# Vector-engine schedule inside a unit: placement of the embedding split and of the diagonal expansion for the next unit

A Trainium2 kernel in raw Bass, reviewed for correctness before it was run.

## The reference

~~~python
import numpy as np
import jax
import jax.numpy as jnp
def _softmax(x, axis=-1):
    return jax.nn.softmax(x, axis=axis)
def _gelu(x):
    return jax.nn.gelu(x, approximate=True)
def _silu(x):
    return jax.nn.silu(x)
def _sigmoid(x):
    return jax.nn.sigmoid(x)
def _layernorm(x, axis=-1, eps=1e-05):
    m = jnp.mean(x, axis=axis, keepdims=True)
    v = jnp.var(x, axis=axis, keepdims=True)
    return (x - m) / jnp.sqrt(v + eps)
def _scatter_add(tgt, idx, src, axis=0):
    return tgt.at[idx].add(src)
def _segment_sum(src, seg, n):
    return jax.ops.segment_sum(src, seg, n)
kernel_name = 'mk_dlrm_tower_d1_rec_r8_34af9f'
def setup_inputs(seed: int=0):
    np.random.seed(seed)
    _w = jnp.asarray
    def _rec_inputs():
        import jax
        import jax.numpy as jnp
        _tk = jax.random.key(seed)
        dense_ctx = jax.random.normal(jax.random.fold_in(_tk, 190), (512, 16), jnp.float32)
        ids = jnp.stack([jax.random.randint(jax.random.fold_in(_tk, 200 + f), (512,), 0, v, jnp.int32) for f, v in enumerate([125000, 1000, 125000, 1000, 125000, 1000, 12500, 1000, 1250, 125000, 1000, 1000, 12500, 1250, 1000, 1000, 1250, 1000, 125000, 12500, 125000, 1000, 1250, 125000])], axis=1)
        tbl_0 = 0.05 * jax.random.normal(jax.random.fold_in(_tk, 500 + 0), (125000, 16), jnp.float32)
        tbl_1 = 0.05 * jax.random.normal(jax.random.fold_in(_tk, 500 + 1), (1000, 16), jnp.float32)
        tbl_2 = 0.05 * jax.random.normal(jax.random.fold_in(_tk, 500 + 2), (125000, 16), jnp.float32)
        tbl_3 = 0.05 * jax.random.normal(jax.random.fold_in(_tk, 500 + 3), (1000, 16), jnp.float32)
        tbl_4 = 0.05 * jax.random.normal(jax.random.fold_in(_tk, 500 + 4), (125000, 16), jnp.float32)
        tbl_5 = 0.05 * jax.random.normal(jax.random.fold_in(_tk, 500 + 5), (1000, 16), jnp.float32)
        tbl_6 = 0.05 * jax.random.normal(jax.random.fold_in(_tk, 500 + 6), (12500, 16), jnp.float32)
        tbl_7 = 0.05 * jax.random.normal(jax.random.fold_in(_tk, 500 + 7), (1000, 16), jnp.float32)
        tbl_8 = 0.05 * jax.random.normal(jax.random.fold_in(_tk, 500 + 8), (1250, 16), jnp.float32)
        tbl_9 = 0.05 * jax.random.normal(jax.random.fold_in(_tk, 500 + 9), (125000, 16), jnp.float32)
        tbl_10 = 0.05 * jax.random.normal(jax.random.fold_in(_tk, 500 + 10), (1000, 16), jnp.float32)
        tbl_11 = 0.05 * jax.random.normal(jax.random.fold_in(_tk, 500 + 11), (1000, 16), jnp.float32)
        tbl_12 = 0.05 * jax.random.normal(jax.random.fold_in(_tk, 500 + 12), (12500, 16), jnp.float32)
        tbl_13 = 0.05 * jax.random.normal(jax.random.fold_in(_tk, 500 + 13), (1250, 16), jnp.float32)
        tbl_14 = 0.05 * jax.random.normal(jax.random.fold_in(_tk, 500 + 14), (1000, 16), jnp.float32)
        tbl_15 = 0.05 * jax.random.normal(jax.random.fold_in(_tk, 500 + 15), (1000, 16), jnp.float32)
        tbl_16 = 0.05 * jax.random.normal(jax.random.fold_in(_tk, 500 + 16), (1250, 16), jnp.float32)
        tbl_17 = 0.05 * jax.random.normal(jax.random.fold_in(_tk, 500 + 17), (1000, 16), jnp.float32)
        tbl_18 = 0.05 * jax.random.normal(jax.random.fold_in(_tk, 500 + 18), (125000, 16), jnp.float32)
        tbl_19 = 0.05 * jax.random.normal(jax.random.fold_in(_tk, 500 + 19), (12500, 16), jnp.float32)
        tbl_20 = 0.05 * jax.random.normal(jax.random.fold_in(_tk, 500 + 20), (125000, 16), jnp.float32)
        tbl_21 = 0.05 * jax.random.normal(jax.random.fold_in(_tk, 500 + 21), (1000, 16), jnp.float32)
        tbl_22 = 0.05 * jax.random.normal(jax.random.fold_in(_tk, 500 + 22), (1250, 16), jnp.float32)
        tbl_23 = 0.05 * jax.random.normal(jax.random.fold_in(_tk, 500 + 23), (125000, 16), jnp.float32)
        _rk = jax.random.fold_in(_tk, 7)
        W_top1 = 0.0693375 * jax.random.normal(jax.random.fold_in(_tk, 801), (208, 512), jnp.float32)
        W_top2 = 0.0441942 * jax.random.normal(jax.random.fold_in(_tk, 802), (512, 256), jnp.float32)
        W_top3 = 0.0625 * jax.random.normal(jax.random.fold_in(_tk, 803), (256, 1), jnp.float32)
        b_top1 = jnp.zeros((512,), jnp.float32)
        b_top2 = jnp.zeros((256,), jnp.float32)
        return (dense_ctx, ids, tbl_0, tbl_1, tbl_2, tbl_3, tbl_4, tbl_5, tbl_6, tbl_7, tbl_8, tbl_9, tbl_10, tbl_11, tbl_12, tbl_13, tbl_14, tbl_15, tbl_16, tbl_17, tbl_18, tbl_19, tbl_20, tbl_21, tbl_22, tbl_23, W_top1, b_top1, W_top2, b_top2, W_top3)
    dense_ctx, ids, tbl_0, tbl_1, tbl_2, tbl_3, tbl_4, tbl_5, tbl_6, tbl_7, tbl_8, tbl_9, tbl_10, tbl_11, tbl_12, tbl_13, tbl_14, tbl_15, tbl_16, tbl_17, tbl_18, tbl_19, tbl_20, tbl_21, tbl_22, tbl_23, W_top1, b_top1, W_top2, b_top2, W_top3 = _rec_inputs()
    def _L0_rec_setup():
        import jax, jax.numpy as jnp
        import numpy as np
        B, F, D = (512, 24, 16)
        LAYER_SIZES = [64, 64, 64]
        def _cin_forward(X0, Ws):
            F_ = X0.shape[1]
            Xk = X0
            outs = []
            for W in Ws:
                H_prev = Xk.shape[1]
                Wr = W.reshape(F_, H_prev, W.shape[1])
                Xk = jnp.einsum('bfd,bhd,fho->bod', X0, Xk, Wr)
                outs.append(Xk.sum(axis=2))
            return jnp.concatenate(outs, axis=1)
        key = jax.random.key(seed)
        k0, k1, k2, k3 = jax.random.split(key, 4)
        X0 = jax.random.normal(k0, (B, F, D), dtype=jnp.float32)
        prev = F
        Ws = []
        for k, h in zip((k1, k2, k3), LAYER_SIZES):
            Ws.append(jax.random.normal(k, (prev * F, h), dtype=jnp.float32) * 0.01)
            prev = h
        return {'X0': X0, 'W0': Ws[0], 'W1': Ws[1], 'W2': Ws[2]}
    _L0_rec_all = _L0_rec_setup()
    _L0_rec_in = {k: v for k, v in _L0_rec_all.items() if k in ('W0', 'W1', 'W2')}
    del _L0_rec_all
    return {'dense_ctx': dense_ctx, 'ids': ids, 'tbl_0': tbl_0, 'tbl_1': tbl_1, 'tbl_2': tbl_2, 'tbl_3': tbl_3, 'tbl_4': tbl_4, 'tbl_5': tbl_5, 'tbl_6': tbl_6, 'tbl_7': tbl_7, 'tbl_8': tbl_8, 'tbl_9': tbl_9, 'tbl_10': tbl_10, 'tbl_11': tbl_11, 'tbl_12': tbl_12, 'tbl_13': tbl_13, 'tbl_14': tbl_14, 'tbl_15': tbl_15, 'tbl_16': tbl_16, 'tbl_17': tbl_17, 'tbl_18': tbl_18, 'tbl_19': tbl_19, 'tbl_20': tbl_20, 'tbl_21': tbl_21, 'tbl_22': tbl_22, 'tbl_23': tbl_23, 'W_top1': W_top1, 'b_top1': b_top1, 'W_top2': W_top2, 'b_top2': b_top2, 'W_top3': W_top3, 'L0_rec_W0': _L0_rec_in['W0'], 'L0_rec_W1': _L0_rec_in['W1'], 'L0_rec_W2': _L0_rec_in['W2']}
def reference(dense_ctx, ids, tbl_0, tbl_1, tbl_2, tbl_3, tbl_4, tbl_5, tbl_6, tbl_7, tbl_8, tbl_9, tbl_10, tbl_11, tbl_12, tbl_13, tbl_14, tbl_15, tbl_16, tbl_17, tbl_18, tbl_19, tbl_20, tbl_21, tbl_22, tbl_23, W_top1, b_top1, W_top2, b_top2, W_top3, L0_rec_W0, L0_rec_W1, L0_rec_W2):
    import jax
    import jax.numpy as jnp
    def _L0_rec_ref(X0, W0, W1, W2):
        import jax, jax.numpy as jnp
        import numpy as np
        B, F, D = (512, 24, 16)
        LAYER_SIZES = [64, 64, 64]
        def _cin_forward(X0, Ws):
            F_ = X0.shape[1]
            Xk = X0
            outs = []
            for W in Ws:
                H_prev = Xk.shape[1]
                Wr = W.reshape(F_, H_prev, W.shape[1])
                Xk = jnp.einsum('bfd,bhd,fho->bod', X0, Xk, Wr)
                outs.append(Xk.sum(axis=2))
            return jnp.concatenate(outs, axis=1)
        return _cin_forward(X0, (W0, W1, W2))
    e = jnp.stack([tbl_0[ids[:, 0]], tbl_1[ids[:, 1]], tbl_2[ids[:, 2]], tbl_3[ids[:, 3]], tbl_4[ids[:, 4]], tbl_5[ids[:, 5]], tbl_6[ids[:, 6]], tbl_7[ids[:, 7]], tbl_8[ids[:, 8]], tbl_9[ids[:, 9]], tbl_10[ids[:, 10]], tbl_11[ids[:, 11]], tbl_12[ids[:, 12]], tbl_13[ids[:, 13]], tbl_14[ids[:, 14]], tbl_15[ids[:, 15]], tbl_16[ids[:, 16]], tbl_17[ids[:, 17]], tbl_18[ids[:, 18]], tbl_19[ids[:, 19]], tbl_20[ids[:, 20]], tbl_21[ids[:, 21]], tbl_22[ids[:, 22]], tbl_23[ids[:, 23]]], axis=1)
    z = _L0_rec_ref(e, L0_rec_W0, L0_rec_W1, L0_rec_W2)
    z = z.reshape(z.shape[0], -1)
    h = jnp.concatenate([z, dense_ctx], axis=1)
    h = jnp.maximum(h @ W_top1 + b_top1, 0.0)
    h = jnp.maximum(h @ W_top2 + b_top2, 0.0)
    y = h @ W_top3
    return y
_drawn_inputs = setup_inputs
def setup_inputs(seed=0):
    import zlib
    import numpy as np
    out = dict(_drawn_inputs(seed))
    spreads = {'b_top1': (0.0, 0.1), 'b_top2': (0.0, 0.1)}
    factors = {'tbl_0': 8.0,
     'tbl_1': 8.0,
     'tbl_2': 8.0,
     'tbl_3': 8.0,
     'tbl_4': 8.0,
     'tbl_5': 8.0,
     'tbl_6': 8.0,
     'tbl_7': 8.0,
     'tbl_8': 8.0,
     'tbl_9': 8.0,
     'tbl_10': 8.0,
     'tbl_11': 8.0,
     'tbl_12': 8.0,
     'tbl_13': 8.0,
     'tbl_14': 8.0,
     'tbl_15': 8.0,
     'tbl_16': 8.0,
     'tbl_17': 8.0,
     'tbl_18': 8.0,
     'tbl_19': 8.0,
     'tbl_20': 8.0,
     'tbl_21': 8.0,
     'tbl_22': 8.0,
     'tbl_23': 8.0,
     'L0_rec_W0': 8.0,
     'L0_rec_W1': 8.0,
     'L0_rec_W2': 8.0}
    for name, (base, spread) in spreads.items():
        noise = np.random.default_rng([zlib.crc32(name.encode()), seed]).standard_normal(out[name].shape)
        drawn = base * np.exp(spread * noise) if base else spread * noise
        out[name] = jnp.asarray(drawn.astype(out[name].dtype))
    for name, factor in factors.items():
        out[name] = (out[name] * factor).astype(out[name].dtype)
    return out
~~~

## The kernel before

This version passed the check below.

~~~python
import concourse.bass as bass
from concourse import mybir
from contextlib import ExitStack
import numpy as np
F32 = mybir.dt.float32
BF16 = mybir.dt.bfloat16
I32 = mybir.dt.int32
ALU = mybir.AluOpType
ACT = mybir.ActivationFunctionType
AX = mybir.AxisListType
B, F, D, H = 512, 24, 16, 64
PARTS = 3
UNIT_B = 64
UNITS = B // UNIT_B
GB = 8
GROUPS = UNIT_B // GB
CG = GROUPS // 2
CHUNK = CG * GB * D
POS = 2 * CHUNK
FH = F // 2
TS = 3
DMA_STEPS = ((3, 6), (6, 9), (9, 12))
PAIRS = F * (F + 1) // 2
PT = 3
PR = PAIRS // PT
W0K = 6
W0R = F * F // W0K
GF = (FH + 1) * GB
SPREAD_STEP = 9
RING = 6
PAD_AT = 9
FIRST_LATE = 2
D_CTX, N1, N2 = 16, 512, 256
M1, M2 = N1 // 128, N2 // 128
C_PAIR, C_SPREAD = 0, PAIRS
C_JOIN = C_SPREAD + TS * 128
C_EYE = C_JOIN + F
C_SEL = C_EYE + 64
C_F32 = 128 + GB
BATCHES = ((0, 6), (6, 2))
def dlrm_tower(nc, a, out):
    ctx = ExitStack()
    with ctx:
        def sb(name, shape, dt=F32):
            return ctx.enter_context(nc.sbuf_tensor(name, shape, dt))
        def ps(name, cols=512):
            return ctx.enter_context(nc.psum_tensor(name, [128, cols], F32))
        def sem(name):
            return ctx.enter_context(nc.semaphore(name))
        lookup = sb("lookup_sb", [128, (UNITS + 1) * FH], I32)
        rows = sb("rows", [128, UNITS, FH], I32)
        sel_f32 = sb("sel_f32", [128, C_SEL])
        sel = sb("sel", [128, C_SEL], BF16)
        cf = sb("cf", [128, C_F32])
        fold = sb("fold", [W0R, W0K, PAIRS])
        w0 = sb("w0", [W0R, W0K, H])
        w0p = sb("w0p", [PR, PT, H])
        w1 = sb("w1", [128, FH, H])
        w2 = sb("w2", [128, FH, H])
        wt1a = sb("wt1a", [128, N1])
        wt1b = sb("wt1b", [H + D_CTX, N1])
        wt2 = sb("wt2", [128, M1, N2])
        wt3 = sb("wt3", [128, M2])
        b1 = sb("b1", [128, M1])
        b2 = sb("b2", [128, M2])
        emb = sb("emb", [128, 2, FH * D])
        rest = sb("rest", [128, FH * D])
        xs = sb("xs", [128, D, 64], BF16)
        xt = sb("xt", [128, 2, POS], BF16)
        xf = sb("xf", [F, POS])
        xf_dram = nc.dram_tensor("xf_dram", (2, F, POS), F32, kind="Internal").ap()
        xspread = sb("xspread", [128, FH - TS, POS])
        xdiag = sb("xdiag", [128, 2, GROUPS, F + 1, GB])
        sq = sb("sq", [PR, PT, 2, CHUNK])
        x1 = sb("x1", [128, 2, POS])
        prod = sb("prod", [128, RING, POS])
        x2 = sb("x2", [128, CHUNK])
        x2t = sb("x2t", [128, CG, 128])
        gram = sb("gram", [128, UNITS * FH * UNIT_B])
        z12 = sb("z12", [128, B])
        z3d = sb("z3d", [H + D_CTX, B])
        h1 = sb("h1", [128, M1, B])
        h2 = sb("h2", [128, M2, B])
        y = sb("y", [1, B])
        spread_ps = [ps(f"spread{i}", POS) for i in range(2)]
        x2_ps, x1_ps, pair_ps, misc = ps("x2_ps"), ps("x1_ps"), ps("pair_ps"), ps("misc")
        misc_bf = misc[:, :].bitcast(BF16)
        ids_in, rows_done, sel_in, sel_done, cf_in = (sem(n) for n in (
            "ids_in", "rows_done", "sel_in", "sel_done", "cf_in"))
        w0_in, w1_in, w2_in, top_in, pad_done, ones_done = (sem(n) for n in (
            "w0_in", "w1_in", "w2_in", "top_in", "pad_done", "ones_done"))
        gathered = [sem("gathered_even"), sem("gathered_odd")]
        split_step, split_done = sem("split_step"), sem("split_done")
        w0p_mm, w0p_done = sem("w0p_mm"), sem("w0p_done")
        xt_mm, xt_done = sem("xt_mm"), sem("xt_done")
        xf_mm, xf_done, xf_stored = sem("xf_mm"), sem("xf_done"), sem("xf_stored")
        spread_in = [sem(f"spread_in{i}") for i in range(len(DMA_STEPS))]
        join_mm, xdiag_done = sem("join_mm"), sem("xdiag_done")
        pair_mm, sq_done = sem("pair_mm"), sem("sq_done")
        x1_mm, x1_done, z1_done = sem("x1_mm"), sem("x1_done"), sem("z1_done")
        spread_mm, prod_done, x2_mm, x2_done = sem("spread_mm"), sem("prod_done"), sem("x2_mm"), sem("x2_done")
        x2t_mm, x2t_done = sem("x2t_mm"), sem("x2t_done")
        gram_mm, gram_done = sem("gram_mm"), sem("gram_done")
        z3_mm, z3_half, z3_done, h1_mm, h1_done = sem("z3_mm"), sem("z3_half"), sem("z3_done"), sem("h1_mm"), sem("h1_done")
        h2_mm, h2_done, y_mm, y_done, stored = (sem(n) for n in ("h2_mm", "h2_done", "y_mm", "y_done", "stored"))
        eye_f = cf[:, 0:128]
        block_mask = cf[:, 128:128 + GB]
        spread_halves = [s[:, CHUNK * c:CHUNK * (c + 1)] for s in spread_ps for c in range(2)]
        pair_banks = [pair_ps[:, :]] + [spread_halves[i] for i in (2, 3, 0, 1, 2)]
        first_pairs = [pair_ps[:, :], x2_ps[:, :]] + spread_halves
        h2_banks = (spread_halves[0:M2], (pair_ps, x1_ps))
        y_banks = (spread_halves[2], misc)
        block = ctx.enter_context(nc.Block())
        def all_units(engine, unit):
            unit(0, 0, True, False)
            with engine.Fori(0, (UNITS - 2) // 2) as i:
                for s in range(2):
                    unit(2 * i + 1 + s, 1 - s, False, False)
            unit(UNITS - 1, 1, False, True)
        @block.sync
        def _(sp):
            sp.dma_start(lookup[:, :], a["lookup"][:, :]).then_inc(ids_in, 16)
            sp.dma_start(fold[:, :, :], a["const_fold"].rearrange("(k p) n -> p k n", p=W0R)).then_inc(w0_in, 16)
            sp.dma_start(w0[:, :, :], a["L0_rec_W0"].rearrange("(k p) o -> p k o", p=W0R)).then_inc(w0_in, 16)
            sp.dma_start(cf[:, :], a["const_f32"][:, :]).then_inc(cf_in, 16)
            for w, name, got in ((w1, "L0_rec_W1", w1_in), (w2, "L0_rec_W2", w2_in)):
                by_step = a[name].rearrange("(q t h) o -> q h t o", q=2, t=FH)
                for q in range(2):
                    sp.dma_start(w[H * q:H * q + H, :, :], by_step[q]).then_inc(got, 16)
            def spread(v, half, is_first):
                sp.wait_ge(xf_done, 2 * v + 2)
                sp.dma_start(xf_dram[half], xf[:, :]).then_inc(xf_stored, 16)
                sp.wait_ge(xf_stored, 16 * v + 16)
                for got, (t0, t1) in zip(spread_in, DMA_STEPS):
                    if not is_first:
                        sp.wait_ge(prod_done, FH * v - (FH - t1))
                    for q in range(2):
                        src = xf_dram[half, FH * q + t0:FH * q + t1, :]
                        sp.dma_start(xspread[H * q:H * q + H, t0 - TS:t1 - TS, :],
                                     src.unsqueeze(0).broadcast_to([H, t1 - t0, POS])).then_inc(got, 16)
            def unit(u, half, is_first, is_last):
                if not is_last:
                    spread(u + 1, 1 - half, False)
            spread(0, 0, True)
            all_units(sp, unit)
            sp.wait_ge(y_done, len(BATCHES))
            sp.dma_start(out.rearrange("b o -> o b"), y[:, :]).then_inc(stored, 16)
            sp.wait_ge(stored, 16)
        @block.gpsimd
        def _(pool):
            pool.wait_ge(ids_in, 16)
            by_unit = lookup[:, :].rearrange("p (u f) -> p u f", f=FH)
            nc.gpsimd.tensor_tensor(rows[:, :, :], by_unit[:, 0:UNITS, :],
                                    by_unit[:, UNITS:, :].broadcast_to([128, UNITS, FH]),
                                    ALU.add).then_inc(rows_done, 1)
            pool.wait_ge(rows_done, 1)
            for u in range(UNITS):
                if u >= 2:
                    pool.wait_ge(split_done, u - 1)
                for f in range(FH):
                    if u == 0 and f == PAD_AT:
                        nc.gpsimd.memset(xs[:, :, PARTS * FH:], 0.0).then_inc(pad_done, 1)
                    nc.gpsimd.indirect_dma_start(
                        out=emb[:, u % 2, D * f:D * (f + 1)], out_offset=None, in_=a["tables"][:, :],
                        in_offset=bass.IndirectOffsetOnAxis(ap=rows[:, u, f:f + 1], axis=0),
                    ).then_inc(gathered[u % 2], 16)
        @block.tensor
        def _(pe):
            def spread(t, half):
                for c in range(2):
                    last = nc.tensor.matmul(spread_ps[t % 2][:, CHUNK * c:CHUNK * (c + 1)],
                                            sel[:, C_SPREAD + 128 * t:C_SPREAD + 128 * (t + 1)],
                                            xt[:, half, CHUNK * c:CHUNK * (c + 1)], start=True, stop=True)
                last.then_inc(spread_mm, 1)
            def back(w, half, t, beside_front):
                if t == 2:
                    pe.wait_ge(x2_done, w + 1)
                    if beside_front:
                        pe.wait_ge(xf_done, 2 * w + 6)
                    for g in range(CG):
                        last = nc.tensor.transpose(misc[:, 128 * g:128 * (g + 1)], x2[:, 128 * g:128 * (g + 1)], eye_f)
                    last.then_inc(x2t_mm, 1)
                if t == 4:
                    pe.wait_ge(x2t_done, w + 1)
                    if beside_front:
                        pe.wait_ge(sq_done, 6 * w + 14)
                    for c, sums in enumerate((misc, pair_ps)):
                        for g in range(CG):
                            for q in range(2):
                                last = nc.tensor.matmul(
                                    sums[H * q:H * q + H, GF * g:GF * g + (FH + q) * GB], x2t[:, g, H * c:H * c + H],
                                    xdiag[:, half, CG * c + g, FH * q:FH * q + FH + q, :].rearrange("p f b -> p (f b)"),
                                    start=True, stop=True)
                        last.then_inc(gram_mm, 1)
            def join(v, half, behind):
                pe.wait_ge(xf_done, 2 * v + 2)
                if behind:
                    pe.wait_ge(gram_done, 2 * v - 2)
                for g in range(GROUPS):
                    last = nc.tensor.matmul(misc[:, F * g:F * (g + 1)], xt[:, half, 128 * g:128 * (g + 1)],
                                            sel[:, C_JOIN:C_JOIN + F], start=True, stop=True)
                last.then_inc(join_mm, 1)
            def front(v, half, t, is_first, behind):
                if t == 0:
                    for d in range(D):
                        for q in range(2):
                            last = nc.tensor.transpose(misc_bf[64 * q:64 * q + 64, UNIT_B * d:UNIT_B * (d + 1)],
                                                       xs[64 * q:64 * q + 64, d, :],
                                                       sel[64 * q:64 * q + 64, C_EYE:C_EYE + 64])
                    last.then_inc(xt_mm, 1)
                if t == 1:
                    pe.wait_ge(xt_done, v + 1)
                    for c in range(2):
                        last = nc.tensor.matmul(misc[64 * c:64 * c + F, :], sel[:, C_JOIN:C_JOIN + F],
                                                xt[:, half, CHUNK * c:CHUNK * (c + 1)], start=True, stop=True)
                    last.then_inc(xf_mm, 1)
                for i in {1: (0,), 2: (1,), 3: (2, 3), 4: (4, 5)}.get(t, ()):
                    if i == 5 and not is_first:
                        pe.wait_ge(sq_done, 6 * v + 2)
                    k, c = i // 2, i % 2
                    nc.tensor.matmul((first_pairs if is_first else pair_banks)[i][0:PR, :],
                                     sel[:, C_PAIR + PR * k:C_PAIR + PR * (k + 1)],
                                     xt[:, half, CHUNK * c:CHUNK * (c + 1)], start=True, stop=True).then_inc(pair_mm, 1)
                if t == 3 and is_first:
                    join(v, half, behind)
                if t in (3, 5, 6):
                    k = (3, 5, 6).index(t)
                    pe.wait_ge(sq_done, 6 * v + 2 * k + 2)
                    if k == 0 and not is_first:
                        pe.wait_ge(x1_done, 4 * v)
                    for c in range(2):
                        last = nc.tensor.matmul(x1_ps[H * c:H * c + H, :], w0p[:, k, :], sq[:, k, c, :],
                                                start=(k == 0), stop=(k == PT - 1))
                    if k == PT - 1:
                        last.then_inc(x1_mm, 1)
                if t == 6 and not is_first:
                    join(v, half, behind)
            g_all = gram[:, :].rearrange("p (u f b) -> p f u b", f=FH, b=UNIT_B)
            def mlp(n, step):
                u0, un = BATCHES[n]
                cols = slice(UNIT_B * u0, UNIT_B * (u0 + un))
                width = UNIT_B * un
                hidden = [bank[:, 0:width] for bank in spread_halves]
                if step == 0:
                    pe.wait_ge(gram_done, 2 * (u0 + un))
                    pe.wait_ge(x1_done, 4 * UNITS)
                    for t in range(0, FH, 2):
                        for s in range(2):
                            last = nc.tensor.matmul(x1_ps[H * s:H * s + H, 0:width], w2[:, t + s, :],
                                                    g_all[:, t + s, u0:u0 + un, :], start=(t == 0), stop=(t == FH - 2))
                    last.then_inc(z3_mm, 1)
                if step == 1:
                    pe.wait_ge(z1_done, u0 + un)
                    if n == 1:
                        pe.wait_ge(y_done, 1)
                    for m in range(M1):
                        nc.tensor.matmul(hidden[m], wt1a[:, 128 * m:128 * (m + 1)], z12[:, cols], start=True, stop=False)
                if step == 2:
                    pe.wait_ge(z3_done, n + 1)
                    for m in range(M1):
                        nc.tensor.matmul(hidden[m], wt1b[:, 128 * m:128 * (m + 1)], z3d[:, cols], start=False,
                                         stop=True).then_inc(h1_mm, 1)
                if 3 <= step < 3 + M1:
                    k = step - 3
                    pe.wait_ge(h1_done, M1 * n + (max(k + 1, M2) if n == 0 else k + 1))
                    for m in range(M2):
                        last = nc.tensor.matmul(h2_banks[n][m][:, 0:width], wt2[:, k, 128 * m:128 * (m + 1)],
                                                h1[:, k, cols], start=(k == 0), stop=(k == M1 - 1))
                        if k == M1 - 1:
                            last.then_inc(h2_mm, 1)
                if step == 3 + M1:
                    for k in range(M2):
                        pe.wait_ge(h2_done, M2 * n + k + 1)
                        last = nc.tensor.matmul(y_banks[n][0:1, 0:width], wt3[:, k:k + 1], h2[:, k, cols],
                                                start=(k == 0), stop=(k == M2 - 1))
                    last.then_inc(y_mm, 1)
            def unit(u, half, is_first, is_last):
                late = FIRST_LATE if is_first else 0
                for t in range(FH):
                    if t == late and not is_last:
                        pe.wait_ge(split_done, u + 2)
                        pe.wait_ge(xdiag_done, u + 1)
                        if is_first:
                            front(u + 1, 1 - half, 0, False, False)
                    pe.wait_ge(prod_done, FH * u + t + 1)
                    if t + 2 < TS:
                        spread(t + 2, half)
                    if 0 <= t - SPREAD_STEP < 2 and not is_last:
                        spread(t - SPREAD_STEP, 1 - half)
                    if t == late and not is_last and not is_first:
                        front(u + 1, 1 - half, 0, False, True)
                    if t == 0 and not is_first:
                        pe.wait_ge(x2_done, u)
                    for c in range(2):
                        last = nc.tensor.matmul(x2_ps[H * c:H * c + H, :], w1[:, t, :],
                                                prod[:, t % RING, CHUNK * c:CHUNK * (c + 1)],
                                                start=(t == 0), stop=(t == FH - 1))
                    last.then_inc(x2_mm, 1)
                    if t > late and not is_last:
                        front(u + 1, 1 - half, t - late, False, not is_first)
                    if not is_first:
                        back(u - 1, 1 - half, t, not is_last)
                    if is_last:
                        for step in MLP_STEPS.get(t, ()):
                            mlp(0, step)
            pe.wait_ge(pad_done, 1)
            pe.wait_ge(w0_in, 32)
            for k in range(PT):
                for r in range(W0K):
                    last = nc.tensor.matmul(misc[0:PR, H * k:H * (k + 1)], fold[:, r, PR * k:PR * (k + 1)], w0[:, r, :],
                                            start=(r == 0), stop=(r == W0K - 1))
            last.then_inc(w0p_mm, 1)
            pe.wait_ge(sel_done, 1)
            pe.wait_ge(cf_in, 16)
            pe.wait_ge(ones_done, 2)
            pe.wait_ge(w0p_done, 1)
            pe.wait_ge(split_done, 1)
            for t in range(7):
                front(0, 0, t, True, False)
            pe.wait_ge(w1_in, 32)
            for t in range(2):
                spread(t, 0)
            pe.wait_ge(w2_in, 32)
            pe.wait_ge(top_in, 16 * 7)
            all_units(pe, unit)
            mlp(0, 5)
            back(UNITS - 1, (UNITS - 1) % 2, 2, False)
            mlp(0, 6)
            back(UNITS - 1, (UNITS - 1) % 2, 4, False)
            mlp(0, 7)
            for step in range(4 + M1):
                mlp(1, step)
        @block.scalar
        def _(act):
            act.dma_start(sel_f32[:, :], a["const_sel"][:, :]).then_inc(sel_in, 16)
            for dst, src in ((wt1a[:, :], a["W_top1"][0:128, :]), (wt1b[:, :], a["W_top1"][128:, :]),
                             (wt2[:, :, :], a["W_top2"].rearrange("(k p) n -> p k n", p=128)), (wt3[:, :], a["W_top3"][:, :]),
                             (b1[:, :], a["b_top1"][:, :]), (b2[:, :], a["b_top2"][:, :]), (z3d[H:, :], a["dense_t"][:, :])):
                act.dma_start(dst, src).then_inc(top_in, 16)
            def copy(o, i):
                return nc.scalar.activation(o, i, ACT.Copy)
            def x2_copy(w):
                act.wait_ge(x2_mm, FH * (w + 1))
                copy(x2[:, :], x2_ps[:, :]).then_inc(x2_done, 1)
            def back(w, t):
                if t == 2:
                    act.wait_ge(x2t_mm, w + 1)
                    copy(x2t[:, :, :].rearrange("p g m -> p (g m)"), misc[:, :]).then_inc(x2t_done, 1)
                if t == 4:
                    for c, bank in enumerate((misc, pair_ps)):
                        act.wait_ge(gram_mm, 2 * w + c + 1)
                        sums = bank[:, 0:CG * GF].rearrange("p (g f b) -> p g f b", g=CG, b=GB)
                        here = gram[:, bass.ds(w * (FH * UNIT_B), FH * UNIT_B)]
                        here = here.rearrange("p (f c g b) -> p c g f b", f=FH, c=2, g=CG)
                        copy(here[:, c], sums[:, :, 0:FH, :])
                        zs = z12[H:2 * H, bass.ds(w * UNIT_B + c * CG * GB, CG * GB)]
                        copy(zs.rearrange("p (g b) -> p g b", g=CG), sums[H:2 * H, :, FH, :]).then_inc(gram_done, 1)
            def front(v, half, t, is_first):
                if t == 0:
                    act.wait_ge(xt_mm, v + 1)
                    copy(xt[:, half, :].rearrange("p (g d b) -> p g d b", g=GROUPS, d=D),
                         misc_bf.rearrange("p (d g b) -> p g d b", d=D, g=GROUPS)).then_inc(xt_done, 1)
                if t == 1 and not is_first:
                    act.wait_ge(xf_stored, 16 * v)
                    act.wait_ge(xf_mm, v + 1)
                    for c in range(2):
                        copy(xf[:, CHUNK * c:CHUNK * (c + 1)], misc[64 * c:64 * c + F, :]).then_inc(xf_done, 1)
                for i in {1: (0,), 2: (1,), 3: (2, 3), 4: (4, 5)}.get(t, ()):
                    if i == 0 and not is_first:
                        act.wait_ge(x1_mm, v)
                    act.wait_ge(pair_mm, 6 * v + i + 1)
                    nc.scalar.activation(sq[:, i // 2, i % 2, :], (first_pairs if is_first else pair_banks)[i][0:PR, :],
                                         ACT.Square).then_inc(sq_done, 1)
                if t == 6:
                    act.wait_ge(x1_mm, v + 1)
                    for c in range(1 if is_first else 2):
                        for q in range(2):
                            copy(x1[H * q:H * q + H, half, CHUNK * c:CHUNK * (c + 1)],
                                 x1_ps[H * c:H * c + H, :]).then_inc(x1_done, 1)
            def mlp(n, step):
                u0, un = BATCHES[n]
                cols = slice(UNIT_B * u0, UNIT_B * (u0 + un))
                width = UNIT_B * un
                if step == 0:
                    act.wait_ge(z3_mm, n + 1)
                    copy(z3d[0:H, cols], x1_ps[H:2 * H, 0:width]).then_inc(z3_half, 1)
                if step == 2:
                    for m in range(M1):
                        act.wait_ge(h1_mm, M1 * n + m + 1)
                        nc.scalar.activation(h1[:, m, cols], spread_halves[m][:, 0:width], ACT.Relu, bias=b1[:, m:m + 1]).then_inc(h1_done, 1)
                if step == 2 + M1:
                    for m in range(M2):
                        act.wait_ge(h2_mm, M2 * n + m + 1)
                        nc.scalar.activation(h2[:, m, cols], h2_banks[n][m][:, 0:width], ACT.Relu,
                                             bias=b2[:, m:m + 1]).then_inc(h2_done, 1)
                if step == 3 + M1:
                    act.wait_ge(y_mm, n + 1)
                    copy(y[:, cols], y_banks[n][0:1, 0:width]).then_inc(y_done, 1)
            def unit(u, half, is_first, is_last):
                late = FIRST_LATE if is_first else 0
                if not is_first:
                    x2_copy(u - 1)
                for t in range(FH):
                    if t >= late and not is_last:
                        front(u + 1, 1 - half, t - late, False)
                    if not is_first:
                        back(u - 1, t)
                    if is_last:
                        for step in MLP_STEPS.get(t, ()):
                            mlp(0, step)
            act.wait_ge(w0p_mm, 1)
            copy(w0p[:, :, :].rearrange("p k o -> p (k o)"), misc[0:PR, 0:PT * H]).then_inc(w0p_done, 1)
            for t in range(7):
                front(0, 0, t, True)
            act.wait_ge(top_in, 16 * 7)
            all_units(act, unit)
            x2_copy(UNITS - 1)
            back(UNITS - 1, 2)
            mlp(0, 6)
            back(UNITS - 1, 4)
            mlp(0, 7)
            for step in range(4 + M1):
                mlp(1, step)
        @block.vector
        def _(dve):
            def split(v, half, step):
                parts = xs[:, :, 0:PARTS * FH].rearrange("p d (s f) -> p s f d", s=PARTS)
                x = emb[:, half, :].rearrange("p (f d) -> p f d", d=D)
                r = rest[:, :].rearrange("p (f d) -> p f d", d=D)
                if step == 0:
                    dve.wait_ge(gathered[half], 8 * FH * (v - half) + 16 * FH)
                    nc.vector.tensor_copy(parts[:, 0], x).then_inc(split_step, 1)
                if step == 1:
                    dve.wait_ge(split_step, 3 * v + 1)
                    nc.vector.tensor_tensor(r, x, parts[:, 0], ALU.subtract).then_inc(split_step, 1)
                if step == 2:
                    dve.wait_ge(split_step, 3 * v + 2)
                    nc.vector.tensor_copy(parts[:, 1], r).then_inc(split_step, 1)
                if step == 3:
                    dve.wait_ge(split_step, 3 * v + 3)
                    nc.vector.tensor_tensor(parts[:, 2], r, parts[:, 1], ALU.subtract).then_inc(split_done, 1)
            def diagonal(v, half):
                dve.wait_ge(join_mm, v + 1)
                shape = [128, GROUPS, F, GB]
                x = misc[:, 0:GROUPS * F].rearrange("p (g f) -> p g f", g=GROUPS)
                nc.vector.tensor_tensor(xdiag[:, half, :, 0:F, :], x.unsqueeze(3).broadcast_to(shape),
                                        block_mask.unsqueeze(1).unsqueeze(1).broadcast_to(shape),
                                        ALU.mult).then_inc(xdiag_done, 1)
            def sum_x1(u, half):
                here = z12[0:H, bass.ds(u * UNIT_B, UNIT_B)].rearrange("p (g b) -> p g b", g=GROUPS)
                nc.vector.tensor_reduce(here, x1[0:H, half, :].rearrange("p (g d b) -> p g b d", g=GROUPS, d=D),
                                        AX.X, ALU.add).then_inc(z1_done, 1)
            def product(u, half, t, is_first):
                if t == 0:
                    dve.wait_ge(x1_done, 4 * u + 4)
                if t < TS:
                    dve.wait_ge(spread_mm, TS * u + t + 1)
                    x = spread_ps[t % 2][:, :]
                else:
                    got = [t0 <= t < t1 for t0, t1 in DMA_STEPS].index(True)
                    dve.wait_ge(spread_in[got], 32 * u + 32)
                    x = xspread[:, t - TS, :]
                if t >= RING or not is_first:
                    dve.wait_ge(x2_mm, FH * u + t - RING + 1)
                nc.vector.tensor_tensor(prod[:, t % RING, :], x, x1[:, half, :], ALU.mult).then_inc(prod_done, 1)
            def unit(u, half, is_first, is_last):
                late = FIRST_LATE if is_first else 0
                for t in range(FH):
                    if t == late and is_first and not is_last:
                        for s in range(4):
                            split(u + 1, 1 - half, s)
                    product(u, half, t, is_first)
                    if t == late and not is_first and not is_last:
                        for s in range(4):
                            split(u + 1, 1 - half, s)
                    if t == (2 if is_first else 2):
                        sum_x1(u, half)
                    if is_last and t == SUM_Z3_STEP:
                        sum_z3(0)
                    if t == DIAGONAL_STEP + is_first and not is_last:
                        diagonal(u + 1, 1 - half)
            def sum_z3(n):
                u0, un = BATCHES[n]
                cols = slice(UNIT_B * u0, UNIT_B * (u0 + un))
                dve.wait_ge(z3_half, n + 1)
                nc.vector.tensor_tensor(z3d[0:H, cols], x1_ps[0:H, 0:UNIT_B * un], z3d[0:H, cols],
                                        ALU.add).then_inc(z3_done, 1)
            dve.wait_ge(sel_in, 16)
            nc.vector.tensor_copy(sel[:, :], sel_f32[:, :]).then_inc(sel_done, 1)
            dve.wait_ge(cf_in, 16)
            for p in range(2):
                nc.vector.tensor_copy(xdiag[:, p, :, F, :],
                                      block_mask.unsqueeze(1).broadcast_to([128, GROUPS, GB])).then_inc(ones_done, 1)
            for s in range(4):
                split(0, 0, s)
            dve.wait_ge(xf_mm, 1)
            for c in range(2):
                nc.vector.tensor_copy(xf[:, CHUNK * c:CHUNK * (c + 1)], misc[64 * c:64 * c + F, :]).then_inc(xf_done, 1)
            diagonal(0, 0)
            dve.wait_ge(x1_mm, 1)
            for q in range(2):
                nc.vector.tensor_copy(x1[H * q:H * q + H, 0, CHUNK:], x1_ps[H:2 * H, :]).then_inc(x1_done, 1)
            all_units(dve, unit)
            sum_z3(1)
DIAGONAL_STEP = 10
MLP_STEPS = {7: (0,), 8: (1,), 9: (2,), 10: (3, 4)}
SUM_Z3_STEP = 9
def constants():
    pairs = [(i, j) for i in range(F) for j in range(i, F)]
    fold = np.zeros((F * F, PAIRS), np.float32)
    add = np.zeros((F, PAIRS), np.float32)
    for m, (i, j) in enumerate(pairs):
        add[i, m] = add[j, m] = 1
        if i != j:
            fold[i * F + j, m] = fold[j * F + i, m] = 0.5
        else:
            fold[i * F:(i + 1) * F, m] = -0.5
            fold[i::F, m] = -0.5
            fold[i * F + i, m] = 1
    spread = np.zeros((F, TS, 128), np.float32)
    for t in range(TS):
        spread[t, t, 0:H] = spread[t + FH, t, H:] = 1
    by_feature = np.concatenate([add, spread.reshape(F, -1), np.eye(F, dtype=np.float32)], axis=1)
    sel = np.zeros((128, C_SEL), np.float32)
    for q in range(2):
        sel[64 * q:64 * q + PARTS * FH, 0:C_EYE] = np.tile(by_feature[FH * q:FH * q + FH], (PARTS, 1))
        sel[64 * q:64 * q + 64, C_EYE:] = np.eye(64)
    const_f32 = np.zeros((128, C_F32), np.float32)
    const_f32[:, 0:128] = np.eye(128)
    const_f32[:, 128:] = np.tile(np.eye(GB), (D, 1))
    return fold, sel, const_f32
def kernel(**inputs):
    import concourse.bacc as bacc
    from concourse.bass_utils import run_bass_kernel_spmd as run
    nc = bacc.Bacc("TRN2", target_bir_lowering=False, num_devices=1)
    arrays = {n: np.ascontiguousarray(x) for n, x in inputs.items()}
    arrays["dense_t"] = np.ascontiguousarray(arrays.pop("dense_ctx").T)
    tables = [arrays.pop(f"tbl_{f}") for f in range(F)]
    first = np.cumsum([0] + [t.shape[0] for t in tables[:-1]]).astype(np.int32)
    arrays["tables"] = np.concatenate(tables, axis=0)
    ids = arrays.pop("ids").reshape(UNITS, UNIT_B, 2, FH).transpose(2, 1, 0, 3).reshape(128, UNITS * FH)
    arrays["lookup"] = np.concatenate([ids, np.repeat(first.reshape(2, FH), UNIT_B, axis=0)], axis=1)
    for name in ("W_top3", "b_top1", "b_top2"):
        arrays[name] = np.ascontiguousarray(arrays[name].reshape(-1, 128).T)
    arrays["const_fold"], arrays["const_sel"], arrays["const_f32"] = constants()
    args = {n: nc.dram_tensor(n, x.shape, mybir.dt.from_np(x.dtype), kind="ExternalInput").ap()
            for n, x in arrays.items()}
    out = nc.dram_tensor("out", (B, 1), F32, kind="ExternalOutput").ap()
    dlrm_tower(nc, args, out)
    r = run(nc, [arrays], core_ids=[0])
    return r.results[0]["out"]
~~~

## The change

The Vector engine prepares the next unit while it forms the products of the current one. This version issues the three-part bf16 split of unit u+1 ahead of the first product in units 1 to 6, so the transposes on the tensor engine can start sooner. It also builds the masked diagonal operand after the last product (step 11) in every unit, where only the first unit did so before. The arithmetic, buffers and semaphores stay as they were, and the `is_first` terms in the conditions of the split and the diagonal go away.

~~~diff
--- before.py
+++ after.py
@@ -465,20 +465,17 @@
                 nc.vector.tensor_tensor(prod[:, t % RING, :], x, x1[:, half, :], ALU.mult).then_inc(prod_done, 1)
             def unit(u, half, is_first, is_last):
                 late = FIRST_LATE if is_first else 0
                 for t in range(FH):
-                    if t == late and is_first and not is_last:
+                    if t == late and not is_last:
                         for s in range(4):
                             split(u + 1, 1 - half, s)
                     product(u, half, t, is_first)
-                    if t == late and not is_first and not is_last:
-                        for s in range(4):
-                            split(u + 1, 1 - half, s)
                     if t == (2 if is_first else 2):
                         sum_x1(u, half)
                     if is_last and t == SUM_Z3_STEP:
                         sum_z3(0)
-                    if t == DIAGONAL_STEP + is_first and not is_last:
+                    if t == DIAGONAL_STEP and not is_last:
                         diagonal(u + 1, 1 - half)
             def sum_z3(n):
                 u0, un = BATCHES[n]
                 cols = slice(UNIT_B * u0, UNIT_B * (u0 + un))
@@ -501,9 +498,9 @@
             for q in range(2):
                 nc.vector.tensor_copy(x1[H * q:H * q + H, 0, CHUNK:], x1_ps[H:2 * H, :]).then_inc(x1_done, 1)
             all_units(dve, unit)
             sum_z3(1)
-DIAGONAL_STEP = 10
+DIAGONAL_STEP = 11
 MLP_STEPS = {7: (0,), 8: (1,), 9: (2,), 10: (3, 4)}
 SUM_Z3_STEP = 9
 def constants():
     pairs = [(i, j) for i in range(F) for j in range(i, F)]
~~~

## The check

The check is the build for the chip, then a run in the instruction-level simulator with its race detector on. The run must end, and the outputs must be finite and agree with the reference within bounds. The ways it can end:

A. it passes
B. a data race: two accesses to the same memory (SBUF, PSUM or DRAM) that nothing orders, a PSUM bank conflict among them
C. a semaphore race: a wait that different increments can meet, or an increment or clear that is not ordered with a wait and can change what the wait sees
D. deadlock or hang: instructions wait on each other for ever, whether the build finds the cycle, the simulator stops, or the run times out
E. NaN or inf turns up in an output or on the way
F. wrong values: finite, but they differ from the reference by more than the check allows
G. a read of memory that was never written or still holds another tile's data, or an access out of bounds
H. the build refuses the kernel: no space, an operand or instruction that the hardware rules do not allow, or a check of the builder such as low-precision accumulation
I. the chip stops the program with an error

## The review, before the run

Only the Vector stream changes. In units 1 to 6 (`late` = 0), `split(u + 1, ...)` now runs before `product(u, half, 0, ...)`, and `diagonal(u + 1, ...)` moves from after product 10 to after product 11. Unit 0 keeps its order: the split before product 2, the diagonal at 10+True = 11. The last unit does neither.

**xs, write after read (most at risk).** The split of u+1 overwrites `xs`, which the transposes of `front(u, ..., 0)` read. In the old order, product(u,0) stood in front with `dve.wait_ge(x1_done, 4 * u + 4)`, which lies behind those transposes. That guard now comes after the split.
- Another guard remains: `diagonal(u)` at step 11 of unit u-1 executes `dve.wait_ge(join_mm, v + 1)` with v = u.
- The tensor engine issues `join(u)` at front step 6, after the transposes at front step 0. The Trainium skill's TensorE page says matmuls complete in program order, so `join_mm` ≥ u+1 means `xs` has been read.
- For split(2): join(1) is at t = 8 of unit 0 and diagonal(1) at t = 11. The guard holds.

**rest and emb.** The four split steps are chained by `split_step` at 3v+1, 3v+2 and 3v+3, with three increments per split. The previous split's reads of `rest` reach this one through `split_done`, the tensor engine, `join_mm` and the diagonal. The gathers into `emb` for unit u wait for `split_done` ≥ u-1, so a half is refilled only after its split.

**gathered.** For v = 2 the wait is 8·12·2 + 192 = 384, which is two batches of 12·16 on the even semaphore. The batch of v+2 cannot start before split(v), so no foreign increment can meet the wait.

**misc, read by the diagonal.** `join(u+1)` writes it at t = 6 of unit u (t = 8 in unit 0). No tensor write to `misc` follows in that unit: back writes at 2 and 4, front at 0, 1 and 6.
- In unit u+1 the next write is the transposes, behind `pe.wait_ge(xdiag_done, u + 1)`. Taken for that unit this is u+2, exactly diagonal(u+1).
- The last unit has no such wait. Its first write to `misc` is `back(6, ..., 2)`, after `prod_done` ≥ 85 at t = 0 and 87 at t = 2. Product(7,0) follows diagonal(7) in the Vector stream, so in-order completion covers it. The old version also depended on that order, since nobody waits for `xdiag_done` ≥ 8.
- Scalar reads of `misc` end before the join, through `xf_done` and `gram_done`.

**xdiag.** diagonal(u+1) overwrites the half that `back(u-1)` reads at t = 4 of unit u. The join at t = 6 follows that read. Gram(7) reads its half well after product(7,0).

**Did anything use prod_done of step 11 as proof of the diagonal?** At t = 11 the tensor engine only does the x2 matmul. Spread at 9 and 10 touches other banks. The sync engine uses `prod_done` only for `xspread`. Nothing depended on it.

**Deadlock.** At t = 0 of unit u the tensor engine waits for split(u+1) and diagonal(u).
- The split needs only the gathers, which need split(u-1).
- diagonal(u) needs join(u) at t = 6 or 8 of unit u-1. That needs products up to that step plus scalar work already reachable.
- product(u-1,11) needs `x2_mm` ≥ 12(u-1)+6.
- product(u,0) needs `x1_done` and the spread issued at t = 9, neither of which needs split(u+1).
- No cycle exists. A slow gather can only delay product 0.

**spread_ps, prod ring, x1.** Their waits are unchanged. Spread(2) still follows `prod_done` of product 0, and the ring wait is still t-6+1.

**Shapes and numerics.** `DIAGONAL_STEP` = 11 is below FH = 12, so the step is reached. Operands and rounding are identical, and the pad columns of `xs` are outside the split.

The place deserving least trust is the `xs` overwrite, which now hangs on the `join_mm` wait in the previous unit's diagonal.

Chances: A 94, B 2.5, C 0.5, D 1.5, E 0.2, F 0.7, G 0.2, H 0.3, I 0.1.

Forecast: A.

## The result

The version passed the check.

## An earlier try

An earlier version of this change failed with a data race:

~~~text
PsumBankConflict: PSUM bank conflict (core 0): Activation READ(spread0) and the earlier PE WRITE(spread0) both use PSUM bank 1, partitions 0-31, and nothing orders them: the earlier instruction is PE instruction #140 and engine Activation is only synchronized with PE instructions through #133. Two engines may not access one 2048-byte PSUM bank within the same 32-partition quadrant at the same time, reads included and whether or not their bytes overlap (here partitions 0-127 on PE and 0-99 on Activation): the bank is one single-ported RAM per partition and the hardware does not arbitrate. On trn2 the NEFF runs to completion and NRT reports TRAINIUM_NC_ERROR_TYPE_PSUM_COLLISION (NRT_EXEC_COMPLETED_WITH_ERR, code 1004), a colliding read can return corrupted data and a colliding Activation or DVE write is mostly dropped; measured for every pairing of a PE write, an Activation read or write and a DVE read or write in one block, clean across quadrants and across banks. Order the two with a semaphore wait, or put them on different banks. (neuron-cc's scheduler fences such pairs, in a pass concourse does not run; Tile serializes the accesses to each PSUM bank.)
[cut]
~~~

From that version to this one:

~~~diff
--- before.py
+++ after.py
@@ -26,7 +26,7 @@
 W0K = 6
 W0R = F * F // W0K
 GF = (FH + 1) * GB
-SPREAD_STEP = 8
+SPREAD_STEP = 9
 RING = 6
 PAD_AT = 9
 FIRST_LATE = 2
@@ -466,18 +466,15 @@
             def unit(u, half, is_first, is_last):
                 late = FIRST_LATE if is_first else 0
                 for t in range(FH):
-                    if t == late and is_first and not is_last:
+                    if t == late and not is_last:
                         for s in range(4):
                             split(u + 1, 1 - half, s)
                     product(u, half, t, is_first)
-                    if t == late and not is_first and not is_last:
-                        for s in range(4):
-                            split(u + 1, 1 - half, s)
                     if t == (2 if is_first else 2):
                         sum_x1(u, half)
                     if is_last and t == SUM_Z3_STEP:
                         sum_z3(0)
-                    if t == DIAGONAL_STEP + is_first and not is_last:
+                    if t == DIAGONAL_STEP and not is_last:
                         diagonal(u + 1, 1 - half)
             def sum_z3(n):
                 u0, un = BATCHES[n]
@@ -502,7 +499,7 @@
                 nc.vector.tensor_copy(x1[H * q:H * q + H, 0, CHUNK:], x1_ps[H:2 * H, :]).then_inc(x1_done, 1)
             all_units(dve, unit)
             sum_z3(1)
-DIAGONAL_STEP = 10
+DIAGONAL_STEP = 11
 MLP_STEPS = {7: (0,), 8: (1,), 9: (2,), 10: (3, 4)}
 SUM_Z3_STEP = 9
 def constants():
~~~

## Which parts matter

Each of these was run through the same check:

- the change without its part at lines 469 to 469 (from `if t == late and is_first and not is_last:`) of the kernel before: deadlocked ("DeadlockException: Deadlock detected! / simulate(): machine quiescent with 6 timeline(s) still parked — deadlock: /   core 0 I-1260: parked on SemWait { wait: SyncWait { sync_type: semaphore, id: 117, ant_name: Some("xt_mm"), wait_mode: sem_ge_reg, wait_value: None, wait_reg: Some("Activation_tmp_1257") }, receive_overhead_ns: 8 }")
- the change without its part at lines 473 to 475 (from `if t == late and not is_first and not is_last:`) of the kernel before: failed with a data race ("RaceCondition: Single-core race (core 0) / READ(xs) without proper synchronization with prior op WRITE(xs) which is DVE instruction #36, but this READ is only synchronized with DVE instructions through #33. / Prior Instruction I-1594 : DVE TensorCopy wait:S[gathered_even]>=R[DVE_tmp_1557] out=[dt.bfloat16@xs_set:[[1024, 128], [1, 12], [64, 16]]] in=[dt.float32@emb_set:[[384, 128], [1, 192]]]  update:S[split_step]++1")
- the change without its part at lines 480 to 480 (from `if t == DIAGONAL_STEP + is_first and not is_last:`) of the kernel before: deadlocked ("DeadlockException: Deadlock detected! / simulate(): machine quiescent with 6 timeline(s) still parked — deadlock: /   core 0 I-1260: parked on SemWait { wait: SyncWait { sync_type: semaphore, id: 117, ant_name: Some("xt_mm"), wait_mode: sem_ge_reg, wait_value: None, wait_reg: Some("Activation_tmp_1257") }, receive_overhead_ns: 8 }")

## Why

The change keeps every operation of the Vector stream and moves two groups of them. Three questions decide the pass: what protects the overwritten `xs`, whether each unit still gets exactly one split and one diagonal, and whether a step number is out of reach.

**xs.** The split of u+1 now starts before product(u, 0), so the wait `dve.wait_ge(x1_done, 4 * u + 4)` no longer stands in front of it in units 1 to 6. Two earlier waits in the Vector stream still cover the transposes of unit u.
- Product(u-1, 11) waits `dve.wait_ge(x2_mm, FH * u + t - RING + 1)`, which for that trip is 12(u-1)+6. The tensor engine reaches that increment at step 5. The transposes of `front(u, ..., 0)` come at step 0, or step 2 in unit 0, so they lie before it.
- Diagonal(u) waits `dve.wait_ge(join_mm, v + 1)`, and the join follows the transposes in the tensor stream.

The opposite direction, split before transpose, is `pe.wait_ge(split_done, u + 2)`. That count means "done" only if each unit is split once. The run that kept both split blocks shows the same kind of fault on `split_step`. The first split has already met the second split's wait for `split_step` at 3v+1, so the second split's step 1 reads `xs` with nothing ordering it after its own step 0, and the detector reported this `READ(xs)`, synchronized only through DVE #33, unordered against the `TensorCopy` (#36) that updates `split_step`.

**Each unit must be split.** Without the part at line 469, units 1 to 6 split nothing.
- In unit 1 the tensor engine stops at step 0 on `split_done` ≥ 3, with the count at 2.
- The Vector stream contains no split(2). It stops at product(1, 2), which needs `spread_mm` ≥ 6; that spread stands after the tensor engine's wait.
- The Scalar engine waits for the third `xt_mm`, the semaphore in the tool message.

**The diagonal step.** FH is 12, so the last step is 11. With `DIAGONAL_STEP` at 11 and `+ is_first` kept, unit 0 looks for step 12 and diagonal(1) is never issued.
- In unit 1 the tensor engine stops at `pe.wait_ge(xdiag_done, u + 1)`, needing 2 with the count at 1.
- The next diagonal in the Vector stream stands after product(1, 2), which needs the spread placed after that same wait.

That run deadlocked. Unit 0 already built its diagonal at step 11; the pair of edits keeps it there and moves units 1 to 6 from 10 to 11.

**misc.** In units 1 to 6, `xdiag_done` holds back the next transposes. The last unit has no such wait. Its first write to `misc` is `back(6, ..., 2)`, behind `prod_done` ≥ 87, and products of unit 7 follow diagonal(7) in the Vector stream.

**The spread of the next unit.** The earlier try had `SPREAD_STEP = 8` and the old Vector order. In unit 0 the spread of tile 0 then stood at step 8, ahead of `front(1, ..., 6)` in the same step. The last square wait passed by then was `sq_done` ≥ 6v+4, from front step 5 at step 7. Squares i = 3 and i = 4 read the two halves of `spread_ps[0]`, and i = 4 was not covered. The report names `spread0`, bank 1, partitions 0-99 on Activation, and PR is 100. At step 9, `sq_done` ≥ 6v+6 has been passed.

**Not settled.** No run removes both guards of `xs`. Line 480 changed with `DIAGONAL_STEP` left at 10 was not run. Nothing shows whether the new order is faster.

## On a chip

No chip run is shown. The `xs` guards rest on tensor work finishing in program order, which the Trainium skill's TensorE page states for matmuls. The code chains the four split steps by `split_step` waits, so same-engine visibility there does not rest on simulator timing; the time gained or lost on a chip is open.

## The review in hindsight

The forecast was right. The deciding step was to ask what orders the split against the transposes of the previous unit once the `x1_done` wait had moved behind it, and to find an earlier wait in the Vector stream. The check that `DIAGONAL_STEP` = 11 is below FH, together with the note that unit 0 keeps 10+True = 11, covers the place where one omitted edit deadlocks.

One real flaw: the review says the overwrite "now hangs on the `join_mm` wait in the previous unit's diagonal". It is guarded at least twice. The ring wait of product(u-1, 11) demands `x2_mm` ≥ 12(u-1)+6, past the transposes. The review quotes that same count under Deadlock and does not use it for `xs`. The place it trusted least is therefore safer than stated.

It passed over `spread_ps` with "Their waits are unchanged". That is true and enough for this change, which leaves `SPREAD_STEP` at 9; it did not count how near the spread at step 9 of unit 0 stands to the square reads. The earlier try shows that margin is one step.

## What to carry to other kernels

When work moves ahead of a wait in its own stream, list the waits still in front of it and count which one passes the last reader of the buffer. When two edits shift a step number together, evaluate the condition for the first trip and compare it with the loop bound: a step that is never reached can become a wait that is never met. A "done" count covers the producer runs that the wait value counts, so a duplicate left behind can be a race. Reused PSUM banks need the same count in the trip whose schedule is shifted, as unit 0 is here.
